# A change to a kernel

A Trainium2 kernel in raw Bass. Each change is traced through the code before it is run; then its result is given, and at the end why.

## The inputs

From the reference program:

~~~python
kernel_name = 'mk_seq_preln_d1_jaxref_r2_728c2d'
_drawn_inputs = setup_inputs
def setup_inputs(seed: int=0):
    np.random.seed(seed)
    _w = jnp.asarray
    def _L0_attn_setup():
        import jax, jax.numpy as jnp
        import numpy as np
        FP32_EPS = 1.1920929e-07
        def rms_norm(x):
            return x * jax.lax.rsqrt(jnp.mean(x * x, axis=-1, keepdims=True) + FP32_EPS)
        key = jax.random.key(seed)
        k1, k2, k3, k4 = jax.random.split(key, 4)
        n_embd, n_qkv = (512, 512)
        B, T = (4, 4096)
        def casted_init(k, out_f, in_f):
            s = 3.0 ** 0.5 * in_f ** (-0.5)
            return jax.random.uniform(k, (out_f, in_f), jnp.float32, -s, s)
        return {'x': jax.random.normal(k1, (B, T, n_embd), jnp.float32), 'w_qkv': casted_init(k2, 3 * n_qkv, n_embd), 'w_swiglu': casted_init(k3, 2 * n_embd, n_qkv), 'w_out': casted_init(k4, n_embd, n_embd)}
    _L0_attn_in = _L0_attn_setup()
    def _L0_ffn_setup():
        import jax, jax.numpy as jnp
        import numpy as np
        E = 8
        K = 2
        B, S, H = (4, 1024, 512)
        key = jax.random.key(seed)
        k1, k2, k3 = jax.random.split(key, 3)
        hidden_states = jax.random.normal(k1, (B, S, H), dtype=jnp.float32)
        weight = jax.random.normal(k2, (E, H, H), dtype=jnp.float32) * 0.02
        bias = jnp.zeros((E, H), dtype=jnp.float32)
        router_weight = jax.random.normal(k3, (E, H), dtype=jnp.float32) * 0.01
        router_bias = jnp.zeros((E,), dtype=jnp.float32)
        return {'hidden_states': hidden_states, 'weight': weight, 'bias': bias, 'router_weight': router_weight, 'router_bias': router_bias}
    _L0_ffn_in = _L0_ffn_setup()
    _d = {'L0_attn_x': _L0_attn_in['x'], 'L0_attn_w_qkv': _L0_attn_in['w_qkv'], 'L0_attn_w_swiglu': _L0_attn_in['w_swiglu'], 'L0_attn_w_out': _L0_attn_in['w_out'], 'L0_ffn_weight': _L0_ffn_in['weight'], 'L0_ffn_bias': _L0_ffn_in['bias'], 'L0_ffn_router_weight': _L0_ffn_in['router_weight'], 'L0_ffn_router_bias': _L0_ffn_in['router_bias']}
    _x0 = _d['L0_attn_x']
    _d['L0_attn_x'] = jax.random.normal(jax.random.fold_in(jax.random.key(seed), 1), (8, 1024, 512), dtype=_x0.dtype)
    del _x0
    return _d
def setup_inputs(seed=0):
    import zlib
    import numpy as np
    out = dict(_drawn_inputs(seed))
    spreads = {'L0_ffn_bias': (0.0, 0.1), 'L0_ffn_router_bias': (0.0, 0.1)}
    factors = {'L0_attn_w_qkv': 2.906}
    for name, (base, spread) in spreads.items():
        noise = np.random.default_rng([zlib.crc32(name.encode()), seed]).standard_normal(out[name].shape)
        drawn = base * np.exp(spread * noise) if base else spread * noise
        out[name] = jnp.asarray(drawn.astype(out[name].dtype))
    for name, factor in factors.items():
        out[name] = (out[name] * factor).astype(out[name].dtype)
    return out
~~~

## The kernel

This version passes the check below. Parts that the changes do not touch are left out, as marked.

~~~python
import numpy as np
import concourse.bass as bass
from concourse import mybir
from contextlib import ExitStack
T = 64
H = 512
E = 8
NP = E * (E - 1) // 2
# ... lines 9 to 15 stand in the diff
LN_EPS = 1e-05
RMS_EPS = 1.1920929e-07
Q1 = 1.0 + RMS_EPS
Q0 = LN_EPS * RMS_EPS
MAGIC = 12582912.0
HALF = 0.5 - 1.0 / 256.0
NSR = 8
def build_program(nc, x, wq, wk, wv, wu, wg, wo, wm, bm, wr, br, consts, out):
    f32, f32r = mybir.dt.float32, mybir.dt.float32r
    bf16, u32, i32 = mybir.dt.bfloat16, mybir.dt.uint32, mybir.dt.int32
    ALU = mybir.AluOpType
    ACT = mybir.ActivationFunctionType
    AX = mybir.AxisListType
    NB = T // BLK
    NJ = EARLY + LATE
    Z = T - 1
    EB = NB - 2
# ... lines 33 to 39 left out
    x1d = nc.dram_tensor("x1_scratch", [T * 128, ROW], f32).ap()
    x1v = x1d.rearrange("(t p) h -> t p h", p=128)
# ... lines 42 to 47 stand in the diff
            return ctx.enter_context(nc.sbuf_tensor(name, shape, dt))
        def sem(name):
            return ctx.enter_context(nc.semaphore(name))
        R = sb("R", [128, E * 4096], f32r)
        F = sb("F", [128, 8 * 512], f32r)
        B = sb("B", [128, 28 * 512 + 32])
        def blk(n, m=1):
            at = n * 512 + (32 if n >= 18 else 0)
            return B[:, at:at + m * 512]
        Rf, Ff = R[:, :].bitcast(f32), F[:, :].bitcast(f32)
        X = [blk(0), blk(1), blk(2)]
# ... lines 59 to 69 left out
        at0 = 20 * 512 + 32
        XG = [B[:, at0 + n * ROW:at0 + (n + 1) * ROW] for n in range(NXG)]
# ... lines 72 to 78 stand in the diff
            return F[:, n * 512:(n + 1) * 512], Ff[:, n * 512:(n + 1) * 512]
        def w3(slot, part, k, lo=0, n=512):
            at = slot * 4096 + part * 2048 + k * 512 + lo
            return R[:, at:at + n]
        ident = sb("ident", [128, 128])
        one = sb("one", [128, 1])
        ones = one[:, 0:1].broadcast_to([128, 128])
# ... lines 86 to 97 left out
        qrow = sb("qrow", [128, NP])
        qnum = sb("qnum", [128, NP])
        jcol = sb("jcol", [128, 1])
# ... lines 101 to 116 left out
        L = sb("L", [128, E, 2 * BLK])
        pot = sb("pot", [128, T], u32)
        rtmp = sb("rtmp", [128, 4 * E * BLK])
        m12 = sb("m12", [128, E * BLK], bf16)
        PM = sb("PM", [128, NP * BLK], bf16)
# ... lines 122 to 128 stand in the diff
        TA = [pG, pU]
        YB = [pK, pV, pQ]
        s = {n: sem("s_" + n) for n in (
# ... lines 132 to 138 stand in the diff
        dix0 = sem("d_ix0")
        dx1st = [sem(f"d_x1st{n}") for n in range(2)]
        dua = sem("d_ua")
        dub = [sem(f"d_ub{n}") for n in range(2)]
        dust = [sem(f"d_ust{n}") for n in range(4)]
# ... lines 144 to 150 stand in the diff
        def nth(i, ring):
            return 16 * (i // ring + 1)
        home = [ST[0], ST[1], blk(16, 4), blk(8, 4), ST[0], ST[1]]
        def HS(u):
            at = 6 * 4096 + (u % 4) * 1024
            return R[:, at:at + 512], R[:, at + 512:at + 1024]
# ... lines 157 to 163 stand in the diff
                    e.wait_ge(s["xs"], i - 2)
                    e.wait_ge(s["xx"], i - 2)
                e.dma_start(X[i % 3], xd[i]).then_inc(dx[i % 3], 16)
# ... lines 167 to 175 left out
            def pair_bias_load():
                e.wait_ge(s["wlo"], 6)
                for a in range(E - 1):
                    n = E - 1 - a
                    e.dma_start(SU[0][FIRST[a]:FIRST[a] + n, :],
                                bm[a:a + 1, :].broadcast_to([n, H])).then_inc(dpbl, 16)
                    e.dma_start(SU[1][FIRST[a]:FIRST[a] + n, :], bm[a + 1:E, :]).then_inc(dpbl, 16)
            def pair_bias_store():
                e.wait_ge(s["pb"], 1)
                e.dma_start(pbd, SU[0][0:NP, :]).then_inc(dpbs, 16)
# ... lines 186 to 194 left out
            def unit_store(u):
                a, b, k = UNITS[u]
                e.wait_ge(s["ul"], u + 1)
# ... lines 198 to 239 stand in the diff
            load_w(0)
            load_w(1)
            load_x(1)
            e.wait_ge(s["setup"], 5)
            for n in range(5):
                e.dma_start(ixd.rearrange("(n p j) o -> n p (j o)", n=5, p=128)[n], zt).then_inc(dix0, 16)
# ... lines 246 to 254 left out
            for i in range(T):
# ... lines 256 to 263 left out
                if i == 3:
                    pair_bias_store()
# ... lines 266 to 273 stand in the diff
            store(Z - 1)
            for t in range(3, 7):
                load_pair(t)
            store(Z)
            load_pair(7)
            for t in range(8, NJ):
# ... lines 280 to 286 stand in the diff
            def pool_x(i):
                r = i % NSR
# ... lines 289 to 291 left out
                p.tensor_scalar(r1[:, r:r + 1], pr[:, r, 0:1], 1.0, None, ALU.add).then_inc(s["r1"], 1)
                if i:
                    p.wait_ge(s["XT"], i)
                p.tensor_scalar(XS, X[i % 3], nm[:, r:r + 1], pr[:, r, 1:2], ALU.add, ALU.mult).then_inc(s["xs"], 1)
# ... lines 296 to 298 left out
                p.tensor_scalar(XX[i % 4], X[i % 3], nm[:, r:r + 1], r1[:, r:r + 1],
                                ALU.add, ALU.mult).then_inc(s["xx"], 1)
            def rms(i, j):
                r = i % NSR
                p.wait_ge(s[f"sq{j}"], i + 1)
                p.tensor_scalar(sa[:, r, j:j + 1], ss[:, r, j:j + 1], 1.0 / H, RMS_EPS,
                                ALU.mult, ALU.add).then_inc(s[f"ra{j}"], 1)
# ... lines 306 to 312 left out
            def yl(i):
# ... lines 314 to 316 left out
                p.tensor_tensor(fr(3)[0], DD, fr(2)[1], ALU.subtract).then_inc(s["yl"], 1)
# ... lines 318 to 327 left out
            def pair_bias():
                p.wait_ge(dpbl, 16 * 2 * (E - 1))
                p.tensor_tensor(SU[0][0:NP, :], SU[0][0:NP, :], SU[1][0:NP, :], ALU.add).then_inc(s["pb"], 1)
            def unit_add(u):
# ... lines 332 to 334 left out
                p.wait_ge(dub[u % 2], nth(u, 2))
# ... lines 336 to 339 left out
                p.tensor_tensor(SU[u % 2], UA[:, k * 512:(k + 1) * 512], UB[u % 2], ALU.add).then_inc(s["ua"], 1)
            def unit_lo(u):
                hi, lo = HS(u)
                p.wait_ge(s["uh"], u + 1)
                p.tensor_tensor(lo, SU[u % 2], hi.bitcast(f32), ALU.subtract).then_inc(s["ul"], 1)
            def place(t):
                if t % BLK == 0:
                    p.wait_ge(s["rt"], placed[t // BLK])
                if t == 0:
                    p.wait_ge(dix0, 80)
# ... lines 350 to 365 stand in the diff
                p.indirect_dma_start(XG[J % NXG], None, x1d[0:have, :], bass.IndirectOffsetOnAxis(ap=idx[:, J:J + 1], axis=0),
                                     bounds_check=have - 1, oob_is_err=False).then_inc(dg[J % NXG], 16)
            def scatter(J):
                p.wait_ge(s["ya"], J + 1)
                p.indirect_dma_start(od, bass.IndirectOffsetOnAxis(ap=idx[:, J:J + 1], axis=0), YO[J % 3], None,
# ... lines 371 to 374 left out
            sent = 0
            for i in range(T):
# ... lines 377 to 390 left out
                for b in range(EB + 1):
                    if i > RM_I[b]:
                        for _ in range(4):
                            if sent < BLK * (b + 1):
                                place(sent)
                                sent += 1
            yl(Z)
            x2n(Z - 1)
# ... lines 399 to 407 stand in the diff
                    for _ in range(2):
# ... lines 409 to 414 stand in the diff
        def scalar_program(a):
# ... lines 416 to 418 left out
            def unit_hi(u):
                hi, lo = HS(u)
                a.wait_ge(s["ua"], u + 1)
                if u >= 4:
                    a.wait_ge(dust[u % 4], nth(u - 4, 4))
                a.activation(hi, SU[u % 2], ACT.Copy).then_inc(s["uh"], 1)
            def xh(i):
                a.wait_ge(s["XT"], i + 1)
                if i:
                    a.wait_ge(s["Qm"], i)
                a.activation(fr(0)[0], pX[:, :], ACT.Copy).then_inc(s["xh"], 1)
            def sq(i, j):
                r = i % NSR
                a.wait_ge(s["Km" if j == 0 else "Qm"], i + 1)
# ... lines 433 to 557 left out
        def vector_program(v):
# ... lines 559 to 579 left out
            def kv(i):
# ... lines 581 to 584 left out
                v.tensor_tensor(KVT, WT, pV[:, :], ALU.mult).then_inc(s["kv"], 1)
# ... lines 586 to 621 left out
            def hl(i):
                v.wait_ge(s["hh"], i + 1)
                v.tensor_tensor(fr(5)[0], pH[:, :], fr(4)[1], ALU.subtract).then_inc(s["hl"], 1)
            def x1(i):
                r = i % NSR
                v.wait_ge(s["Om"], i + 1)
                v.wait_ge(s["xx"], i + 1)
                if i >= 2:
                    v.wait_ge(dx1st[i % 2], nth(i - 2, 2))
                v.scalar_tensor_tensor(out=X1[i % 2], in0=XX[i % 4], scalar=nm[:, r:r + 1], in1=pO[:, :],
                                       op0=ALU.subtract, op1=ALU.add).then_inc(s["x1"], 1)
# ... lines 633 to 638 left out
                v.tensor_scalar(a2[:, r:r + 1], mv2[:, r, 1:2], LN_EPS, None, ALU.add).then_inc(s["ln"], 1)
            def x2l(i):
                v.wait_ge(s["x2t"], i + 1)
                v.tensor_tensor(fr(7)[0], pH[:, :], fr(6)[1], ALU.subtract).then_inc(s["x2l"], 1)
            def lg(i):
                v.wait_ge(s["LTT"], i + 1)
                if i + 4 in RM_I:
# ... lines 646 to 651 stand in the diff
                v.wait_ge(s["gh"], J + 1)
                v.tensor_tensor(fr(2 * (J % 2) + 1)[0], TA[J % 2][:, :], fr(2 * (J % 2))[1],
                                ALU.subtract).then_inc(s["gl"], 1)
            def xb(J):
                if J == 0:
# ... lines 657 to 663 stand in the diff
                v.tensor_tensor(x1_, x1_, B[:, bass.ds(at, 512)], ALU.add).then_inc(s["xb"], 1)
            def ya(J):
                v.wait_ge(s["MM"], J + 1)
                v.wait_ge(s["xb"], J + 1)
                if J >= 3:
                    v.wait_ge(dout[J % 3], nth(J - 3, 3))
                else:
                    v.wait_ge(s[("den", "y", "HT")[J]], T)
                v.tensor_tensor(YO[J % 3], YB[J % 3][:, :], XG[J % NXG][:, 0:512], ALU.add).then_inc(s["ya"], 1)
            done = [0]
            def ready():
                if done[0]:
                    v.wait_ge(s["rt"], done[0])
                done[0] += 1
            def route(b):
# ... lines 679 to 696 left out
                    v.tensor_reduce(mx, Ls.rearrange("p e t -> p t e"), AX.X, ALU.max).then_inc(s["rt"], 1)
# ... lines 698 to 703 left out
                    v.tensor_tensor(en(t1), en(t1), revb, ALU.mult).then_inc(s["rt"], 1)
                    yield
                    ready()
                    v.tensor_reduce(k1, en(t1).rearrange("p e t -> p t e"), AX.X, ALU.max).then_inc(s["rt"], 1)
# ... lines 708 to 713 left out
                v.tensor_tensor(m12[:, :], M1, t1, ALU.add).then_inc(s["rt"], 1)
                yield
                P3, M3 = en(PM[:, :]), en(m12[:, :])
                for c in range(E - 1):
                    ready()
                    w = E - 1 - c
                    v.tensor_tensor(P3[:, FIRST[c]:FIRST[c] + w, :], M3[:, c:c + 1, :].broadcast_to([128, w, n]),
                                    M3[:, c + 1:E, :], ALU.mult).then_inc(s["rt"], 1)
                    yield
                ready()
                v.tensor_tensor_scan(INC[:, :], seg[:, :], PM[:, :], 0.0, ALU.mult, ALU.add).then_inc(s["rt"], 1)
                yield "ranks"
                ready()
                v.wait_ge(s["RM"], b + 1)
                at = rtmp[:, 0:NP * n]
                v.tensor_tensor(at, pX[:, 288:288 + NP * n], PM[:, :], ALU.mult).then_inc(s["rt"], 1)
                yield
                if b >= EB:
                    ready()
                    v.tensor_copy(cnt[:, :], pX[:, 160:160 + NP]).then_inc(s["rt"], 1)
                    yield
                ready()
                v.tensor_tensor(CAR[:, :], CAR[:, :], en(INC[:, :])[:, :, n - 1], ALU.add).then_inc(s["rt"], 1)
                yield
                row = rtmp[:, NP * n:NP * n + n]
                ready()
                v.tensor_reduce(row, en(at).rearrange("p q t -> p t q"), AX.X, ALU.add).then_inc(s["rt"], 1)
                yield
                ready()
# ... lines 743 to 751 stand in the diff
                v.tensor_scalar(f, cnt[:, :], 1.0 / 128, (127.0 / 128 if late else 0.0) - HALF,
                                ALU.mult, ALU.add).then_inc(s["rt"], 1)
                yield
                ready()
                v.tensor_scalar(f, f, MAGIC, MAGIC, ALU.add, ALU.subtract).then_inc(s["rt"], 1)
# ... lines 757 to 763 stand in the diff
                    yield
                    ready()
                    v.tensor_scalar(col, col, -1.0, float(LATE), ALU.mult, ALU.add).then_inc(s["rt"], 1)
                    yield
                    ready()
                    v.tensor_scalar(c, qnum[:, :], col, None, ALU.is_lt).then_inc(s["rt"], 1)
                    yield
# ... lines 771 to 802 stand in the diff
                ready()
                v.tensor_scalar(gb, beg, jcol[:, 0:1], None, ALU.is_le).then_inc(s["rt"], 1)
                yield
                ready()
# ... lines 807 to 875 stand in the diff
                yield from table(1)
            def early_block():
                yield from route(EB)
# ... lines 879 to 882 left out
            v.memset(one[:, :], 1.0).then_inc(s["setup"], 1)
# ... lines 884 to 893 left out
            routing = [iter(())]
# ... lines 895 to 901 stand in the diff
                    if i == BLK * b + BLK - 1 + 5:
                        routing[0] = early_block() if b == EB else route(b)
                m = 2 if i >= BLK * EB + BLK - 1 + 5 else 1
# ... lines 905 to 929 left out
                if i >= 4:
                    lg(i - 4)
                    if i in RM_I:
                        held[0] = False
# ... lines 934 to 940 stand in the diff
                    side(m)
                if i == 0:
                    split_lo(3)
                if i == 1:
                    v.wait_ge(s["wrh"], 1)
                    v.tensor_tensor(wrr[:, :, E:2 * E], wrs[:, :, :], wrf[:, :, 0:E],
                                    ALU.subtract).then_inc(s["wrl"], 1)
# ... lines 948 to 950 left out
            x2l(Z - 2)
# ... lines 952 to 958 stand in the diff
            x2l(Z - 1)
            x1(Z)
            for J in range(NJ):
# ... lines 962 to 964 left out
                if 1 < J + 1 < NJ:
                    gl(J + 1)
                if J == 2:
# ... lines 968 to 979 stand in the diff
                    ins = pe.transpose(dst[:, k * 128:(k + 1) * 128], src[:, k * 128:(k + 1) * 128], ident[:, :])
                return ins
            def token_mm(bank, slot, hi, lo):
# ... lines 983 to 988 left out
            def pe_x(i):
# ... lines 990 to 998 left out
                transposes(pX, XS).then_inc(s["XT"], 1)
# ... lines 1000 to 1034 left out
            def om(i):
# ... lines 1036 to 1040 left out
                token_mm(pO, 5, fr(4)[0], fr(5)[0]).then_inc(s["Om"], 1)
            def pe_r(i):
# ... lines 1043 to 1046 left out
                transposes(pH, X2[i % 2]).then_inc(s["XR"], 1)
            def pe_lg(i):
# ... lines 1049 to 1053 left out
                pe.wait_ge(s["xl"], min(i + 4, Z) + 1)
                if i + 3 in RM_I:
# ... lines 1056 to 1061 stand in the diff
                                    start=(n == 0), stop=(n == 7))
                ins.then_inc(s["LG"], 1)
            def pe_lt(i):
                pe.wait_ge(s["lt"], i + 1)
                pe.wait_ge(s["xl"], min(i + 5, Z) + 1)
                pe.transpose(pX[:, 256:256 + 2 * E], LT[:, :], ident[0:2 * E, 0:2 * E]).then_inc(s["LTT"], 1)
            def ranks(b):
# ... lines 1069 to 1077 left out
                pe.matmul(rk, trib[:, :], PM[:, :], start=True, stop=False)
                pe.matmul(rk, oneb[:, :], CAR[:, :].unsqueeze(2).broadcast_to([128, NP, n]), start=False, stop=False)
                pe.matmul(rk, oneb[:, :], q80[:, :].unsqueeze(2).broadcast_to([128, NP, n]), start=False, stop=False)
                pe.matmul(rk, oneb[:, :], INC[:, :], start=False, stop=True).then_inc(s["RM"], 1)
# ... lines 1082 to 1089 stand in the diff
                    pe.wait_ge(s["gl"], J - 1)
                else:
                    pe.wait_ge(s["h"], T)
                transposes(TA[J % 2], XN[J % 2]).then_inc(s["GT"], 1)
            def mm(J):
                if J == 0:
# ... lines 1096 to 1102 stand in the diff
                if J < 3:
                    pe.wait_ge(s[("scw", "sckv", "den")[J]], T)
# ... lines 1105 to 1113 left out
                ins.then_inc(s["MM"], 1)
# ... lines 1115 to 1141 left out
            pe_lt(Z - 3)
            gm(Z)
# ... lines 1144 to 1149 stand in the diff
            om(Z)
            pe_r(Z - 1)
            pe_lg(Z - 1)
            for J in range(NJ):
# ... lines 1154 to 1162 left out
                    pe_lt(Z)
                if J == RM_J:
# ... lines 1165 to 1176 stand in the diff
            sync_program(e)
# ... lines 1178 to 1189 left out
def kernel(**inputs):
# ... lines 1191 to 1194 left out
    def give(name, a):
        a = np.ascontiguousarray(a)
        arrays[name] = a
        aps[name] = nc.dram_tensor(name, a.shape, mybir.dt.from_np(a.dtype), kind="ExternalInput").ap()
        return aps[name]
# ... lines 1200 to 1206 left out
    consts = {
        "ident": give("c_ident", np.eye(128, dtype=np.float32)),
        "tri": give("c_tri", ((ar[:, None] < ar[None, :]).astype(np.float32) - 1).astype(bf)),
        "oneb": give("c_one", np.ones((128, 128), bf)),
        "rev": give("c_rev", np.tile(np.arange(E, 0, -1, dtype=np.float32), (128, 1))),
# ... lines 1212 to 1218 stand in the diff
    x = give("in_x", inputs["L0_attn_x"])
    wq, wk, wv = [give(f"in_w{n}", wqkv[i * H:(i + 1) * H].T) for i, n in enumerate("qkv")]
    wu, wg = [give(f"in_w{n}", wsw[i * H:(i + 1) * H].T) for i, n in enumerate("ug")]
    wo = give("in_wo", np.asarray(inputs["L0_attn_w_out"]).T)
# ... lines 1223 to 1230 left out
~~~

## The check

Each version is built for the chip and then run in the instruction-level simulator with its race detector on. The run must end, and the outputs must be finite and agree with the reference within bounds. A version can fail by a data race, a semaphore race, a deadlock, NaN or inf, wrong values, a read of memory that it has not written, or a refusal by the build. The simulator fills memory that was never written with NaN and refuses most reads of bytes that still belong to an earlier tile.

## Change 1, to the kernel above

~~~diff
--- before.py
+++ after.py
@@ -9,7 +9,7 @@
 PAIRS = [(a, b) for a in range(E) for b in range(a + 1, E)]
 FIRST = [0] + [sum(E - 1 - c for c in range(a + 1)) for a in range(E - 1)]
 BLK = 8
-EARLY = 16
+EARLY = 20
 LATE = T + NP - 1 - EARLY
 STRIDE = 10240
 ROW = 528
@@ -42,6 +42,7 @@
     pwd = nc.dram_tensor("pair_weights", [NP, 128, 4096], f32).ap()
     pbd = nc.dram_tensor("pair_biases", [NP, H], f32).ap()
     ixd = nc.dram_tensor("token_scratch", [NP * STRIDE, 1], i32).ap()
+    ixr = ixd.rearrange("(r c) o -> r (c o)", c=128)
     ctx = ExitStack()
     with ctx:
         def sb(name, shape, dt=f32):
@@ -72,7 +73,10 @@
         at0 += NXG * ROW
         idx = B[:, at0:at0 + NJ].bitcast(u32)
         at0 = 27 * 512 + 32
-        tw, tb, tp, tr_, tf = [B[0:1, at0 + n * NJ:at0 + (n + 1) * NJ].bitcast(i32) for n in range(5)]
+        tc, tw = [B[0:1, at0 + n * NJ:at0 + (n + 1) * NJ].bitcast(i32) for n in range(2)]
+        at0 += 2 * NJ
+        idi = B[0:LATE, at0:at0 + 128].bitcast(i32)
+        idf = B[0:LATE, at0 + 128:at0 + 256]
         XN = [blk(26), TH_]
         YO = [CW, CKV, S1]
         def fr(n):
@@ -122,7 +126,9 @@
         INC = sb("INC", [128, NP * BLK], bf16)
         CAR = sb("CAR", [128, NP], bf16)
         cnt = sb("cnt", [128, NP])
-        tkn = sb("tkn", [128, NP + 1])
+        tkn, runq, newq = [sb(n, [128, NP]) for n in ("tkn", "runq", "newq")]
+        early = sb("early", [128, 2 + NP])
+        rowi = sb("rowi", [128, 1], u32)
         pK, pV, pQ, pG, pU, pO, pX, pH = [
             ctx.enter_context(nc.psum_tensor(n, [128, 512], f32))
             for n in ["pK", "pV", "pQ", "pG", "pU", "pO", "pX", "pH"]]
@@ -132,7 +138,7 @@
             "setup stat bns xl kv scw sckv den rec y s1 h hl x1 bn2 ln x2l lg rt wlo wrl gl xb ya "
             "whi xh sq0 sq1 expk expq yh th hh x2t lt wrh gh xn uh "
             "pr r1 xs xx ra0 rr0 ra1 rr1 nq yl pr2 x2n ua ul pb "
-            "XT Km Vm Qm TW TKV TQ Gm Um HT Om XR LG LTT RM TT GT MM").split()}
+            "XT Km Vm Qm TW TKV TQ Gm Um HT Om XR LG LTT RM TT IT GT MM").split()}
         dx = [sem(f"d_x{n}") for n in range(3)]
         dw = [sem(f"d_w{n}") for n in range(6)]
         dconst = [sem(f"d_const{n}") for n in range(2)]
@@ -144,7 +150,7 @@
         dpbl = sem("d_pbl")
         dpbs = sem("d_pbs")
         dscat = [sem(f"d_scat{n}") for n in range(2)]
-        did = [sem(f"d_id{n}") for n in range(8)]
+        did = [sem(f"d_id{n}") for n in range(2)]
         dwb = [sem(f"d_wb{n}") for n in range(8)]
         dg = [sem(f"d_g{n}") for n in range(NXG)]
         dout = [sem(f"d_out{n}") for n in range(3)]
@@ -157,7 +163,7 @@
         def units(i):
             return [u for u in (2 * (i - U0), 2 * (i - U0) + 1) if 0 <= u < NU]
         RM_I = [BLK * b + BLK - 1 + 7 for b in range(NB - 2)] + [BLK * EB + BLK - 1 + 6]
-        TT_I, RM_J, TT_J = Z, 5, 9
+        TT_I, RM_J, TT_J, IT_J = Z, 5, 9, 11
         def sync_program(e):
             def load_x(i):
                 if i >= 3:
@@ -198,42 +204,25 @@
                 at = 6 * 4096 + (u % 4) * 1024
                 e.dma_start(pwd[u // 4].rearrange("p (s k n) -> p s k n", s=2, k=4)[:, :, k, :],
                             Rf[:, at:at + 1024].rearrange("p (s n) -> p s n", s=2)).then_inc(dust[u % 4], 16)
-            def load_ids(t):
-                if t == 0:
-                    e.wait_ge(dscat[0], 16 * BLK * (EB + 1))
-                if t == EARLY:
-                    e.wait_ge(dscat[1], 16 * (T - BLK * (EB + 1)))
-                row = e.value_load(tr_[0:1, t:t + 1], min_val=0, max_val=NP * STRIDE - 128)
-                e.dma_start(idx[:, t:t + 1].bitcast(i32), ixd[bass.ds(row, 128), :]).then_inc(did[t % 8], 16)
             def load_pair(t):
                 if t == 0:
                     for u in range(NU - 4, NU):
                         e.wait_ge(dust[u % 4], nth(u, 4))
                     e.wait_ge(dpbs, 16)
-                    e.wait_ge(s["xx"], T)
                 if 2 <= t < 8:
                     e.wait_ge(s[("Km", "Vm", "Qm", "Gm", "Um", "Om")[t - 2]], T)
-                if t == 3:
-                    e.wait_ge(s["XT"], T)
-                if t == 4:
-                    e.wait_ge(s["kv"], T)
-                    e.wait_ge(s["TW"], T)
-                if t == 5:
-                    e.wait_ge(s["TKV"], T)
-                if t == 6:
-                    e.wait_ge(s["TQ"], T)
-                if t == 7:
-                    e.wait_ge(s["yl"], T)
                 if t >= 8:
                     e.wait_ge(s["MM"], t - 7)
                     e.wait_ge(s["xb"], t - 7)
-                pair = e.value_load(tp[0:1, t:t + 1], min_val=0, max_val=NP - 1)
-                new = e.value_load(tf[0:1, t:t + 1], min_val=0, max_val=1)
-                at = e.value_load(tb[0:1, t:t + 1], min_val=0, max_val=7 * 512)
-                e.dma_start(B[:, bass.ds(at, 512)], pbd[bass.ds(pair, 1), :].broadcast_to([128, H]),
-                            cond=new).then_inc(dwb[t % 8], 16)
-                to = e.value_load(tw[0:1, t:t + 1], min_val=0, max_val=7 * 4096)
-                e.dma_start(Rf[:, bass.ds(to, 4096)], pwd[bass.ds(pair, 1), :, :].rearrange("o p n -> p (o n)"),
+                code = e.value_load(tc[0:1, t:t + 1], min_val=0, max_val=NP * 16 - 1)
+                slot, new, pair = code % 8, (code // 8) % 2, code // 16
+                e.dma_start(Rf[:, bass.ds(slot * 4096, 4096)],
+                            pwd[bass.ds(pair, 1), :, :].rearrange("o p n -> p (o n)"),
+                            cond=new, max_dma_last_dim=2048).then_inc(dwb[t % 8], 16)
+                if t < 8:
+                    for name in (("TQ",), ("yl",), ("xx",), (), (), ("XT",), ("kv", "TW"), ("TKV",))[t]:
+                        e.wait_ge(s[name], T)
+                e.dma_start(B[:, bass.ds(slot * 512, 512)], pbd[bass.ds(pair, 1), :].broadcast_to([128, H]),
                             cond=new).then_inc(dwb[t % 8], 16)
             load_x(0)
             e.dma_start(ident[:, :], consts["ident"]).then_inc(dconst[0], 16)
@@ -266,8 +255,6 @@
                 for u in units(i + 1):
                     unit_load(u)
             e.wait_ge(s["rt"], tab_done[0])
-            for t in range(8):
-                load_ids(t)
             load_pair(0)
             load_pair(1)
             load_pair(2)
@@ -280,7 +267,6 @@
                 if t == EARLY:
                     e.wait_ge(s["rt"], tab_done[1])
                 load_pair(t)
-                load_ids(t)
             for t in range(NJ - 3, NJ):
                 e.wait_ge(dout[t % 3], nth(t, 3))
         def pool_program(p):
@@ -350,16 +336,24 @@
                     p.wait_ge(dconst[1], 176)
                 p.indirect_dma_start(ixd, bass.IndirectOffsetOnAxis(ap=pot[:, t:t + 1], axis=0),
                                      tok[:, t:t + 1], None).then_inc(dscat[t // (BLK * (EB + 1))], 16)
+            def read_ids(late):
+                lo, nj = (BLK * (EB + 1), LATE) if late else (0, EARLY)
+                hi = T if late else BLK * (EB + 1)
+                p.wait_ge(dscat[late], 16 * (hi - lo))
+                p.wait_ge(s["rt"], rows_made[late])
+                p.indirect_dma_start(idi[0:nj, :], None, ixr,
+                                     bass.IndirectOffsetOnAxis(ap=rowi[0:nj, 0:1], axis=0)).then_inc(did[late], 16)
             def gather(J):
                 if J == 0:
+                    p.wait_ge(s["rt"], ids_made[0])
                     for t in (BLK * (EB + 1) - 2, BLK * (EB + 1) - 1):
                         p.wait_ge(dx1st[t % 2], nth(t, 2))
                     p.wait_ge(s["ua"], NU)
                     p.wait_ge(s["ul"], NU)
                 if J == EARLY:
+                    p.wait_ge(s["rt"], ids_made[1])
                     for t in (T - 2, T - 1):
                         p.wait_ge(dx1st[t % 2], nth(t, 2))
-                p.wait_ge(did[J % 8], nth(J, 8))
                 if J >= NXG:
                     p.wait_ge(s["ya"], J - NXG + 1)
                 have = T * 128 if J >= EARLY else 128 * BLK * (EB + 1)
@@ -399,9 +393,11 @@
             while sent < BLK * (EB + 1):
                 place(sent)
                 sent += 1
+            read_ids(0)
             for J in range(NXG - 1):
                 gather(J)
             x2n(Z)
+            asked = NJ
             for J in range(1, NJ):
                 scatter(J - 1)
                 if J > RM_J:
@@ -409,6 +405,10 @@
                         if sent < T:
                             place(sent)
                             sent += 1
+                            if sent == T:
+                                asked = J
+                if J == asked + 1:
+                    read_ids(1)
                 if J + NXG - 2 < NJ:
                     gather(J + NXG - 2)
             scatter(NJ - 1)
@@ -646,6 +646,8 @@
                     v.wait_ge(s["RM"], RM_I.index(i + 4) + 1)
                 if i + 4 == TT_I:
                     v.wait_ge(s["TT"], 1)
+                if i == Z - 2:
+                    v.wait_ge(s["IT"], 1)
                 v.tensor_reduce(L[:, :, i % (2 * BLK)], pX[:, 256:256 + 2 * E].rearrange("p (s e) -> p e s", e=E),
                                 AX.X, ALU.add).then_inc(s["lg"], 1)
             def gl(J):
@@ -657,7 +659,7 @@
                     v.wait_ge(s["rt"], tab_done[0])
                 if J == EARLY:
                     v.wait_ge(s["rt"], tab_done[1])
-                at = v.value_load(tb[0:1, J:J + 1], min_val=0, max_val=7 * 512)
+                at = v.value_load(tw[0:1, J:J + 1], min_val=0, max_val=7) * 512
                 v.wait_ge(dwb[J % 8], 2 * nth(J, 8))
                 v.wait_ge(s["xn"], J + 1)
                 x1_ = XG[J % NXG][:, 0:512]
@@ -743,9 +745,15 @@
                 v.tensor_copy(pot[:, b * n:(b + 1) * n], row).then_inc(s["rt"], 1)
                 yield
             def table(late):
-                c, f, end, beg, ro, ge, gb = [rtmp[:, k * 32:k * 32 + NP] for k in range(7)]
-                col, pc, rc = [rtmp[:, 224 + k:225 + k] for k in range(3)]
+                f, end, beg, c, ge, gb, hold = [rtmp[:, k * 32:k * 32 + NP] for k in range(7)]
+                col, sl, fl = [rtmp[:, 224 + k:225 + k] for k in range(3)]
+                c3 = rtmp[:, 228:231]
+                q4 = PM[:, 0:6 * NP].bitcast(f32).rearrange("p (a q) -> p a q", a=3)
+                o4 = INC[:, 0:6 * NP].bitcast(f32).rearrange("p (a q) -> p a q", a=3)
+                ise, cume = early[:, 2:2 + NP], hold
+                nrun, big = early[:, 0:1], early[:, 1:2]
                 j0, nj = (EARLY, LATE) if late else (0, EARLY)
+                now = slice(j0, j0 + nj)
                 if not late:
                     v.wait_ge(s["ul"], NU)
                 ready()
@@ -757,7 +765,10 @@
                 yield
                 if late:
                     ready()
-                    v.tensor_tensor(f, f, tkn[:, 0:NP], ALU.subtract).then_inc(s["rt"], 1)
+                    v.tensor_tensor(f, f, tkn[:, :], ALU.subtract).then_inc(s["rt"], 1)
+                    yield
+                    ready()
+                    v.tensor_scalar(f, f, 1.0, None, ALU.max).then_inc(s["rt"], 1)
                     yield
                     ready()
                     v.tensor_reduce(col, f, AX.X, ALU.add).then_inc(s["rt"], 1)
@@ -771,32 +782,73 @@
                     ready()
                     v.tensor_tensor(f, f, c, ALU.add).then_inc(s["rt"], 1)
                     yield
-                ready()
-                v.tensor_tensor_scan(end, ones[:, 0:NP], f, 0.0, ALU.mult, ALU.add).then_inc(s["rt"], 1)
-                yield
+                    ready()
+                    v.tensor_tensor(ge, f, ise, ALU.mult).then_inc(s["rt"], 1)
+                    yield
+                    ready()
+                    v.tensor_tensor(gb, f, ge, ALU.subtract).then_inc(s["rt"], 1)
+                    yield
+                    ready()
+                    v.tensor_tensor_scan(c, ones[:, 0:NP], ge, 0.0, ALU.mult, ALU.add).then_inc(s["rt"], 1)
+                    yield
+                    ready()
+                    v.tensor_tensor_scan(end, ones[:, 0:NP], gb, c[:, NP - 1:NP], ALU.mult, ALU.add).then_inc(s["rt"], 1)
+                    yield
+                    ready()
+                    v.tensor_tensor(c, c, end, ALU.subtract).then_inc(s["rt"], 1)
+                    yield
+                    ready()
+                    v.tensor_tensor(c, c, ise, ALU.mult).then_inc(s["rt"], 1)
+                    yield
+                    ready()
+                    v.tensor_tensor(end, end, c, ALU.add).then_inc(s["rt"], 1)
+                    yield
+                else:
+                    ready()
+                    v.tensor_tensor_scan(end, ones[:, 0:NP], f, 0.0, ALU.mult, ALU.add).then_inc(s["rt"], 1)
+                    yield
                 ready()
                 v.tensor_tensor(beg, end, f, ALU.subtract).then_inc(s["rt"], 1)
                 yield
                 if late:
                     ready()
-                    v.tensor_tensor(c, tkn[:, 0:NP], beg, ALU.subtract).then_inc(s["rt"], 1)
-                    yield
-                    ready()
-                    v.scalar_tensor_tensor(out=ro, in0=c, scalar=128.0, in1=qrow[:, :],
-                                           op0=ALU.mult, op1=ALU.add).then_inc(s["rt"], 1)
+                    v.tensor_tensor(c, tkn[:, :], beg, ALU.subtract).then_inc(s["rt"], 1)
+                    yield
+                    ready()
+                    v.tensor_tensor(q4[:, 0, :], c, qrow[:, :], ALU.add).then_inc(s["rt"], 1)
                     yield
                 else:
                     ready()
                     v.tensor_scalar(c, beg, -1.0, float(EARLY), ALU.mult, ALU.add).then_inc(s["rt"], 1)
                     yield
                     ready()
-                    v.scalar_tensor_tensor(out=tkn[:, 0:NP], in0=c, scalar=0.0, in1=f,
+                    v.scalar_tensor_tensor(out=tkn[:, :], in0=c, scalar=0.0, in1=f,
                                            op0=ALU.max, op1=ALU.min).then_inc(s["rt"], 1)
                     yield
                     ready()
-                    v.scalar_tensor_tensor(out=ro, in0=beg, scalar=-128.0, in1=qrow[:, :],
-                                           op0=ALU.mult, op1=ALU.add).then_inc(s["rt"], 1)
-                    yield
+                    v.tensor_scalar(ise, tkn[:, :], 0.0, None, ALU.is_gt).then_inc(s["rt"], 1)
+                    yield
+                    ready()
+                    v.tensor_tensor_scan(cume, ones[:, 0:NP], ise, 0.0, ALU.mult, ALU.add).then_inc(s["rt"], 1)
+                    yield
+                    ready()
+                    v.tensor_copy(nrun, cume[:, NP - 1:NP]).then_inc(s["rt"], 1)
+                    yield
+                    ready()
+                    v.tensor_scalar(runq[:, :], cume, 5.0, None, ALU.add).then_inc(s["rt"], 1)
+                    yield
+                    ready()
+                    v.tensor_copy(newq[:, :], ise).then_inc(s["rt"], 1)
+                    yield
+                    ready()
+                    v.tensor_tensor(q4[:, 0, :], qrow[:, :], beg, ALU.subtract).then_inc(s["rt"], 1)
+                    yield
+                ready()
+                v.tensor_copy(q4[:, 1, :], qnum[:, :]).then_inc(s["rt"], 1)
+                yield
+                ready()
+                v.tensor_copy(q4[:, 2, :], runq[:, :]).then_inc(s["rt"], 1)
+                yield
                 ready()
                 v.tensor_scalar(ge, end, jcol[:, 0:1], None, ALU.is_le).then_inc(s["rt"], 1)
                 yield
@@ -807,69 +859,84 @@
                 v.tensor_tensor(gb, gb, ge, ALU.subtract).then_inc(s["rt"], 1)
                 yield
                 ready()
-                v.tensor_reduce(pc, ge, AX.X, ALU.add).then_inc(s["rt"], 1)
-                yield
-                ready()
-                v.tensor_tensor(gb, gb, ro, ALU.mult).then_inc(s["rt"], 1)
-                yield
-                ready()
-                v.tensor_reduce(col, gb, AX.X, ALU.add).then_inc(s["rt"], 1)
-                yield
-                ready()
-                v.scalar_tensor_tensor(out=rc, in0=jcol[:, 0:1], scalar=128.0, in1=col,
+                v.tensor_tensor(o4, q4, gb.unsqueeze(1).broadcast_to([128, 3, NP]), ALU.mult).then_inc(s["rt"], 1)
+                yield
+                ready()
+                v.tensor_reduce(c3, o4, AX.X, ALU.add).then_inc(s["rt"], 1)
+                yield
+                ready()
+                v.tensor_tensor(rowi[:, :], c3[:, 0:1], jcol[:, :], ALU.add).then_inc(s["rt"], 1)
+                yield
+                ready()
+                v.scalar_tensor_tensor(out=ge, in0=beg, scalar=jcol[:, 0:1], in1=newq[:, :],
+                                       op0=ALU.is_equal, op1=ALU.mult).then_inc(s["rt"], 1)
+                yield
+                ready()
+                v.tensor_reduce(fl, ge, AX.X, ALU.add).then_inc(s["rt"], 1)
+                yield
+                ready()
+                v.tensor_scalar(sl, c3[:, 2:3], 0.125, 1.0 / 16 - 0.5, ALU.mult, ALU.add).then_inc(s["rt"], 1)
+                yield
+                ready()
+                v.tensor_scalar(sl, sl, MAGIC, MAGIC, ALU.add, ALU.subtract).then_inc(s["rt"], 1)
+                yield
+                ready()
+                v.scalar_tensor_tensor(out=sl, in0=sl, scalar=-8.0, in1=c3[:, 2:3],
+                                       op0=ALU.mult, op1=ALU.add).then_inc(s["rt"], 1)
+                yield
+                ready()
+                v.scalar_tensor_tensor(out=col, in0=c3[:, 1:2], scalar=16.0, in1=sl,
+                                       op0=ALU.mult, op1=ALU.add).then_inc(s["rt"], 1)
+                yield
+                ready()
+                v.scalar_tensor_tensor(out=col, in0=fl, scalar=8.0, in1=col,
                                        op0=ALU.mult, op1=ALU.add).then_inc(s["rt"], 1)
                 yield "rows"
-                prow, run = PM[0:1, 0:2 * nj].bitcast(f32), INC[0:1, 0:2 * nj].bitcast(f32)
-                fr_, b8 = rtmp[0:1, 0:nj], rtmp[0:1, 80:80 + nj]
-                now = slice(j0, j0 + nj)
                 ready()
                 v.wait_ge(s["TT"], 1 + late)
-                v.tensor_copy(prow, pX[0:1, 288:288 + nj]).then_inc(s["rt"], 1)
-                yield
-                ready()
-                v.tensor_copy(tr_[:, now], pX[0:1, 384:384 + nj]).then_inc(s["rt"], 1)
-                yield
-                ready()
-                v.tensor_copy(tp[:, now], prow).then_inc(s["rt"], 1)
-                yield
-                ready()
-                v.tensor_tensor(run[:, 1:nj], prow[:, 1:nj], prow[:, 0:nj - 1], ALU.not_equal).then_inc(s["rt"], 1)
-                yield
-                ready()
-                v.memset(run[:, 0:1], 1.0).then_inc(s["rt"], 1)
-                yield
-                ready()
-                v.tensor_copy(tf[:, now], run).then_inc(s["rt"], 1)
-                yield
-                ready()
-                v.tensor_tensor_scan(fr_, one[0:1, 0:1].broadcast_to([1, nj]), run,
-                                     tkn[0:1, NP:NP + 1] if late else -1.0, ALU.mult, ALU.add).then_inc(s["rt"], 1)
+                v.tensor_copy(tc[:, now], pX[0:1, 288:288 + nj]).then_inc(s["rt"], 1)
+                yield
+                ready()
+                v.tensor_copy(tw[:, now], pX[0:1, 384:384 + nj]).then_inc(s["rt"], 1)
                 yield
                 if not late:
                     ready()
-                    v.tensor_copy(tkn[0:1, NP:NP + 1], fr_[:, nj - 1:nj]).then_inc(s["rt"], 1)
-                    yield
-                ready()
-                v.tensor_scalar(b8, fr_, 0.125, 1.0 / 16 - 0.5, ALU.mult, ALU.add).then_inc(s["rt"], 1)
-                yield
-                ready()
-                v.tensor_scalar(b8, b8, MAGIC, MAGIC, ALU.add, ALU.subtract).then_inc(s["rt"], 1)
-                yield
-                ready()
-                v.scalar_tensor_tensor(out=b8, in0=b8, scalar=-8.0, in1=fr_,
-                                       op0=ALU.mult, op1=ALU.add).then_inc(s["rt"], 1)
-                yield
-                ready()
-                v.tensor_scalar(tb[:, now], b8, 512.0, None, ALU.mult).then_inc(s["rt"], 1)
-                yield
-                ready()
-                v.tensor_scalar(run, b8, 2.0, -8.0, ALU.is_ge, ALU.mult).then_inc(s["rt"], 1)
-                yield
-                ready()
-                v.tensor_tensor(b8, b8, run, ALU.add).then_inc(s["rt"], 1)
-                yield
-                ready()
-                v.tensor_scalar(tw[:, now], b8, 6.0, 4096.0, ALU.add, ALU.mult).then_inc(s["rt"], 1)
+                    v.tensor_scalar(big, nrun, 8.5, None, ALU.is_ge).then_inc(s["rt"], 1)
+                    yield
+                    ready()
+                    v.tensor_scalar(c, qnum[:, :], 1.0, nrun, ALU.add, ALU.add).then_inc(s["rt"], 1)
+                    yield
+                    ready()
+                    v.tensor_tensor(c, c, cume, ALU.subtract).then_inc(s["rt"], 1)
+                    yield
+                    ready()
+                    v.tensor_tensor(ge, cume, c, ALU.subtract).then_inc(s["rt"], 1)
+                    yield
+                    ready()
+                    v.tensor_tensor(ge, ge, ise, ALU.mult).then_inc(s["rt"], 1)
+                    yield
+                    ready()
+                    v.tensor_tensor(c, c, ge, ALU.add).then_inc(s["rt"], 1)
+                    yield
+                    ready()
+                    v.tensor_tensor(col, nrun, big, ALU.mult).then_inc(s["rt"], 1)
+                    yield
+                    ready()
+                    v.tensor_scalar(runq[:, :], c, col, 5.0, ALU.add, ALU.add).then_inc(s["rt"], 1)
+                    yield
+                    ready()
+                    v.tensor_scalar(c, ise, -1.0, 1.0, ALU.mult, ALU.add).then_inc(s["rt"], 1)
+                    yield
+                    ready()
+                    v.tensor_scalar(newq[:, :], c, big, None, ALU.max).then_inc(s["rt"], 1)
+                    yield
+                ready()
+                v.wait_ge(did[late], 16)
+                v.tensor_copy(idf[0:nj, :], idi[0:nj, :]).then_inc(s["rt"], 1)
+                yield "ids"
+                ready()
+                v.wait_ge(s["IT"], 1 + late)
+                v.tensor_copy(idx[:, now], pX[:, 288:288 + nj]).then_inc(s["rt"], 1)
                 yield
             def last_block():
                 yield from route(NB - 1)
@@ -895,7 +962,7 @@
             held = [False]
             def side(m=1):
                 for _ in range(m):
-                    if not held[0] and next(routing[0], None) in ("ranks", "rows"):
+                    if not held[0] and next(routing[0], None) in ("ranks", "rows", "ids"):
                         held[0] = True
             for i in range(T):
                 for b in range(EB + 1):
@@ -934,7 +1001,7 @@
                         side(6)
                     if i == TT_I:
                         held[0] = False
-                        side(15)
+                        side(2)
                     side(m)
                 if i:
                     hc(i - 1)
@@ -952,7 +1019,10 @@
             lg(Z - 3)
             x1(Z - 1)
             hc(Z)
+            side(11)
             lg(Z - 2)
+            held[0] = False
+            side(1)
             hl(Z)
             gl(0)
             gl(1)
@@ -968,12 +1038,12 @@
                     lg(Z)
                     routing[0] = last_block()
                     held[0] = False
-                if J in (RM_J + 1, TT_J + 1):
+                if J in (RM_J + 1, TT_J + 1, IT_J + 1):
                     held[0] = False
-                side(8)
+                side(10)
                 xb(J)
                 ya(J)
-            assert done[0] == tab_done[1], (done[0], tab_done)
+            assert done[0] == ids_made[1], (done[0], ids_made)
         def tensor_program(pe):
             def transposes(dst, src):
                 for k in range(4):
@@ -1056,6 +1126,8 @@
                     pe.wait_ge(s["rt"], ranks_read[RM_I.index(i + 3)])
                 if i + 3 == TT_I:
                     pe.wait_ge(s["rt"], rows_made[0] + 2)
+                if i == Z - 1:
+                    pe.wait_ge(s["rt"], ids_made[0])
                 for n in range(8):
                     ins = pe.matmul(pX[0:2 * E, 0:128], wrr[:, n % 4, :],
                                     fr(6 + n // 4)[0][:, n % 4 * 128:(n % 4 + 1) * 128],
@@ -1082,8 +1154,12 @@
             def rows(late):
                 nj = LATE if late else EARLY
                 pe.wait_ge(s["rt"], rows_made[late])
-                pe.transpose(pX[0:1, 288:288 + nj], rtmp[0:nj, 225:226], ident[0:nj, 0:nj])
-                pe.transpose(pX[0:1, 384:384 + nj], rtmp[0:nj, 226:227], ident[0:nj, 0:nj]).then_inc(s["TT"], 1)
+                pe.transpose(pX[0:1, 288:288 + nj], rtmp[0:nj, 224:225], ident[0:nj, 0:nj])
+                pe.transpose(pX[0:1, 384:384 + nj], rtmp[0:nj, 225:226], ident[0:nj, 0:nj]).then_inc(s["TT"], 1)
+            def ids(late):
+                nj = LATE if late else EARLY
+                pe.wait_ge(s["rt"], ids_made[late] - 1)
+                pe.transpose(pX[:, 288:288 + nj], idf[0:nj, :], ident[0:nj, 0:nj]).then_inc(s["IT"], 1)
             def gt(J):
                 pe.wait_ge(s["xn"], J + 1)
                 if J >= 2:
@@ -1096,7 +1172,7 @@
                     pe.wait_ge(s["rt"], tab_done[0])
                 if J == EARLY:
                     pe.wait_ge(s["rt"], tab_done[1])
-                at = pe.value_load(tw[0:1, J:J + 1], min_val=0, max_val=7 * 4096)
+                at = pe.value_load(tw[0:1, J:J + 1], min_val=0, max_val=7) * 4096
                 hi, lo = fr(2 * (J % 2))[0], fr(2 * (J % 2) + 1)[0]
                 bank = YB[J % 3]
                 pe.wait_ge(dwb[J % 8], 2 * nth(J, 8))
@@ -1144,6 +1220,7 @@
             pe_lg(Z - 2)
             um(Z)
             pe_lt(Z - 2)
+            ids(0)
             pe_h(Z)
             gt(0)
             gt(1)
@@ -1165,12 +1242,15 @@
                     ranks(NB - 1)
                 if J == TT_J:
                     rows(1)
-        base = [24 * b for b in range(NB - 1)] + [24 * (NB - 2) + 25 + 29]
+                if J == IT_J:
+                    ids(1)
+        base = [24 * b for b in range(NB - 1)] + [24 * (NB - 2) + 25 + 41]
         marks_made = [n + 20 for n in base]
         ranks_read = [n + (22 if b >= EB else 21) for b, n in enumerate(base)]
         placed = [n + (25 if b >= EB else 24) for b, n in enumerate(base)]
-        rows_made = [placed[EB] + 14, placed[NB - 1] + 18]
-        tab_done = [placed[EB] + 29, placed[NB - 1] + 32]
+        rows_made = [placed[EB] + 27, placed[NB - 1] + 33]
+        tab_done = [rows_made[0] + 2, rows_made[1] + 2]
+        ids_made = [placed[EB] + 41, placed[NB - 1] + 37]
         block = ctx.enter_context(nc.Block())
         @block.sync
         def _(e):
@@ -1212,7 +1292,7 @@
         "seg": give("c_seg", seg.reshape(128, NP * BLK).astype(bf)),
         "tok": give("c_tok", (ar[:, None] + 128 * np.arange(T)[None, :]).astype(np.int32)),
         "q80": give("c_q80", np.tile(STRIDE // 128 * q, (128, 1)).astype(bf)),
-        "qrow": give("c_qrow", np.tile(STRIDE * q, (128, 1))),
+        "qrow": give("c_qrow", np.tile(STRIDE // 128 * q, (128, 1))),
         "qnum": give("c_qnum", np.tile(q, (128, 1))),
         "jcol": give("c_jcol", ar[:, None].astype(np.float32)),
     }
~~~

### Trace

1. Hunks in order.
 - EARLY 16→20, so LATE = 64+28-1-20 = 71 and NJ stays 91.
 - `ixr`: a view of `ixd` in 2240 rows of 128.
 - Block 27 of `B`: five int tables become `tc`, `tw`, `idi`, `idf`.
 - `runq`, `newq`, `early`, `rowi` added; `tkn` narrowed; semaphore `IT` added, `did` cut to 2, `IT_J` = 11.
 - Sync: `load_ids` removed; `load_pair` decodes one code, weights first, and the bias slot equals the weight slot.
 - Pool: `read_ids`; `gather` waits on `ids_made`.
 - Vector: `lg(Z-2)` waits `IT`, `table` rewritten, `side` counts changed.
 - PE: `rows` columns moved, `ids` added, `pe_lg(Z-1)` gains a wait, `tw` is scaled by 4096.
 - Mark constants, and `qrow` in units of rows.

2. Space in block 27. 2*91 + 128 + 128 = 438 words of 512, on partitions 0..70. The old tables sat on partition 0 only. Could pool still be using these bytes as staging? The vector waits `s["ul"] >= NU` before the early table, and `read_ids` waits `rows_made[0]`, later on that chain. The new small tensors add about 344 bytes per partition; the total cannot be formed from the printed lines.

3. Count of `rt` marks, early.
 - f, f, end, beg, c, tkn, ise, cume, nrun, runq, newq: 11.
 - q4 three times: 14. ge, gb, gb: 17. o4, c3, rowi: 20. ge, fl: 22. sl three times: 25. col twice: 27 = `rows_made[0]`.
 - tc, tw: 29. Ten more: 39. idf: 40. idx: 41 = `ids_made[0]`, and `base` uses 41.

 Late: 8 up to `f+c` including the new max, 7 for the reorder (15), beg 16, c 17, q4 18 to 20, then 13 more: 33. tc, tw 35, idf 36, idx 37. All constants agree; the PE's `ids_made - 1` is the idf copy.

4. Job arithmetic. `f` is raised to at least 1 late. Can the sum exceed 71? With n pairs holding a partial tile, the ceilings sum to at most 64 + n - 1, and exact pairs add at most 28 - n: 91 - 20 = 71. That needs at least one partial pair, which drawn data gives. The padding need is at most 27 jobs, and `qnum < col` can supply it. Early: 56 tiles less under 28 leaves more than 20 full jobs.

5. Late order. For started pairs `end` becomes the scan of `ge`; the others begin at `c[:, NP-1:NP]`. So started pairs come first and [beg, end) tiles 0..70. Run numbers: started pairs keep `cume`, the others take nrun + their rank. If nrun >= 9, all are shifted by nrun and reloaded (`newq` = 1). With nrun = 8 the ninth run overwrites run 1's slot at least eight jobs after run 1's last late job, so `MM >= t-7` covers it. The first-job flag `beg == j` times `newq` holds for j = 0 as well.

6. Slots. run 1 → 1+5 = 6, slot 6, then 7, 0, 1. Floor by MAGIC: remainder 0 gives k-0.4375, remainder 7 gives k+0.4375, both round to k. code = 16*pair + 8*new + slot, at most 447, and the decode matches. Bias slot 6 needs TQ, 7 needs yl, 0 needs xx, 3 XT, 4 kv and TW, 5 TKV: the list at t = 0..7 gives exactly the waits the old t = 6, 7, 0, 3, 4, 5 had. Run number never exceeds job number, so a slot's wait has always been met. Weights at t = 0 keep the `dust` waits. `max_dma_last_dim` is judged by the builder; nothing printed refuses it.

7. Does the longer early table reach `rows` before `lg(59)` waits for TT? From the release at i = 61, 5 + 27 = 32 instructions are needed. Some `side` calls lie in lines left out. The passing code needs 20 marks for ordinary blocks from i = 8b+12 to the `lg` of i = 8b+14 at m = 1; if k calls are made per iteration, two of them after `lg`, 3k-2 >= 20 and k >= 8. Then 6 + 4 + 2k + 2(k-2) >= 38. Thirty-two fit, on that inference. After it, `side(2)` emits tc and tw, exactly what `pe_lg(60)` awaits.

8. Early ids, possible cycle. `side(11)` covers what remains up to idf, where the vector waits `did[0]`. Pool reaches `read_ids(0)` after `yl(Z)`, `x2n(Z-1)` and places up to 55; `x1(Z-1)` and `hc(Z)` stand before `side(11)`, and `placed[EB]` is older. So `did[0]` arrives. PE then does `ids(0)` after `pe_lt(Z-2)`; `lg(Z-2)` waits LTT and IT, and `side(1)` copies idx. `gather(0)` waits `ids_made[0]`. No edge returns.

9. Bank pX. `ids(0)` writes columns 288..307; the vector's next pX read, `lg(Z-2)`, waits `IT`. The following PE write, `pe_lg(Z-1)`, waits `ids_made[0]`, past the idx copy. The Trainium skill's PSUM page makes two engines in one bank and quadrant an error, and both directions are closed. Late: `ids(1)` waits for idf, after tc and tw were read.

10. Late timing. last_block starts at J = 2; twenty marks fit in J = 2 and 3. From J = 6, ten per job: 5 + 33 = 38 by J = 9, where PE runs `rows(1)`. Pool sends two per J from J = 6, so `sent` = 64 at J = 9, `asked` = 9, and `read_ids(1)` runs at J = 10 after `scatter(9)`, which needs `ya` of job 9, already issued. The vector blocks on `did[1]` at J = 10 before `ya(10)`, and pool does not need that. `ids(1)` at J = 11, idx at J = 12. Job 20 reads its tables afterwards.

11. DRAM and reuse. Could a late scatter into `ixd` race the early read? `place(56)` comes after `gather(0)`, which waits `ids_made[0]`, beyond `did[0]`. The Trainium skill's DMA page says a dependent DMA must wait for the first one's completion semaphore; both reads wait `dscat`. `rowi`, `idi` and `idf` are rewritten only after `did[0]` and `IT`. `rtmp` column 224 is rewritten by `col` after TT.

12. Operands. PM and INC hold 168 of 224 bf16 each, 84 words, after RM. `rowi` reaches at most 80 rows per pair. `idi[0:nj]` is filled whole before idf reads it. The fill value in `zt` lies in lines left out; it now passes through fp32.

13. Weighing: no fault on the printed lines. The riskiest new access is the idx copy out of pX against `pe_lg(Z-1)`, closed by `pe.wait_ge(s["rt"], ids_made[0])`. Residual doubt: the hidden `side` calls and the fill value. The forecast is that it passes.

Verdict before the run: it passes the check (chance of passing: 80 in 100).

### Result

The version passed the check.

## Why change 1 passed

A near version failed with a data race:

~~~text
PsumBankConflict: PSUM bank conflict (core 0): PE WRITE(pX) and the earlier DVE READ(pX) both use PSUM bank 6, partitions 0-31, and nothing orders them: the earlier instruction is DVE instruction #1970 and engine PE is only synchronized with DVE instructions through #1969.
Prior Instruction I-16608 : DVE TensorCopy wait:S[s_rt]>=197 out=[dt.int32@B_set+13947:[[14368, 1], [1, 16]]] in=[dt.float32@pX_set+384:[[512, 1], [1, 16]]]  update:S[s_rt]++1
[cut]
~~~

From that version to this one:

~~~diff
--- before.py
+++ after.py
@@ -10,5 +10,5 @@
 FIRST = [0] + [sum(E - 1 - c for c in range(a + 1)) for a in range(E - 1)]
 BLK = 8
-EARLY = 16
+EARLY = 20
 LATE = T + NP - 1 - EARLY
 STRIDE = 10240
@@ -1041,5 +1041,5 @@
                 if J in (RM_J + 1, TT_J + 1, IT_J + 1):
                     held[0] = False
-                side(8)
+                side(10)
                 xb(J)
                 ya(J)
@@ -1245,11 +1245,11 @@
                 if J == IT_J:
                     ids(1)
-        base = [24 * b for b in range(NB - 1)] + [24 * (NB - 2) + 25 + 40]
+        base = [24 * b for b in range(NB - 1)] + [24 * (NB - 2) + 25 + 41]
         marks_made = [n + 20 for n in base]
         ranks_read = [n + (22 if b >= EB else 21) for b, n in enumerate(base)]
         placed = [n + (25 if b >= EB else 24) for b, n in enumerate(base)]
-        rows_made = [placed[EB] + 26, placed[NB - 1] + 33]
+        rows_made = [placed[EB] + 27, placed[NB - 1] + 33]
         tab_done = [rows_made[0] + 2, rows_made[1] + 2]
-        ids_made = [placed[EB] + 40, placed[NB - 1] + 37]
+        ids_made = [placed[EB] + 41, placed[NB - 1] + 37]
         block = ctx.enter_context(nc.Block())
         @block.sync
~~~

The rule comes from the code: PE may write pX again only after the vector engine's last read of it, and for the early `tc` and `tw` copies PE knows that read only by a hand-counted `rt` value.

`placed[EB]` = 144 + 25 = 169. The early table makes 27 marks up to `yield "rows"`, so rows end at 196; the `tc` copy is mark 197 and the `tw` copy mark 198. `rows_made = [placed[EB] + 27, ...]` gives 196, and `pe.wait_ge(s["rt"], rows_made[0] + 2)` waits for 198, covering both copies.

In the near version the constant was 26: the wait was for 197, the `tc` copy only. The message fits exactly: DVE #1970 reads pX from column 384, waits `S[s_rt]>=197`, and makes mark 198, while PE is synchronized only through #1969. The message names no PE instruction; the write is likely the logit matmul of `pe_lg(60)`, which has that wait.

The 40s in `base` and `ids_made` were short in the same way: `ids(0)` would have waited for 208 although the `idf` copy is mark 209 (that effect not run).

The PSUM page says two engines in one bank and quadrant at once raise an error even on different columns, which agrees with the message.

On a chip. No chip run of this version is shown, and a pass in the simulator leaves that open.

The trace in hindsight. Step 3 decided it: its recount gives 27, 29, 40 and 41 early and 33, 35, 36 and 37 late, and the printed constants match. The near version had the early count one too low, 26 for 27 and 40 for 41; its late constants 33 and 37 were the same. `EARLY` and `side(10)` also differ, but neither changes the number of early marks or this wait. Step 7 then ties "exactly what `pe_lg(60)` awaits" to the two copies, and step 9 closes the later pX reuse; the riskiest access named in step 13 is a neighbour of the one that broke.



Step 7 rested on an inference about `side` calls in left-out lines, step 12 on the unseen fill of `zt`, and step 6 left `max_dma_last_dim` to the builder. The pass settles these for the simulator and these inputs only.

To carry over. When instructions are added to a chain whose consumers wait on hand-counted semaphore marks, recount every mark and check that the wait before a PSUM bank is rewritten covers the last read of that bank, not the one before it.
